# A change to a kernel

A Trainium2 kernel in Tile. Each change is traced through the code before it is run; then its result is given, and at the end why.

## The inputs

The reference program's inputs, by name, type and shape:

~~~text
x: float32 [4, 32, 128, 128]
L0_conv_norm1_w: float32 [1]
L0_conv_norm1_b: float32 [1]
L0_conv_Kcw: float32 [1, 32, 32, 17, 2]
L0_conv_Ksw: float32 [32, 1]
L0_conv_Qcw: float32 [1, 32, 32, 17, 2]
L0_conv_Qsw: float32 [32, 1]
L0_conv_Vcw: float32 [1, 32, 32, 17, 2]
L0_conv_Vsw: float32 [32, 1]
L0_conv_Pcw: float32 [32, 1, 64, 33, 2]
L0_conv_Psw: float32 [1, 32]
L0_conv_attn_w: float32 [1]
L0_conv_attn_b: float32 [1]
L0_conv_norm2_w: float32 [1]
L0_conv_norm2_b: float32 [1]
L0_conv_m0cw: float32 [1, 1, 64, 33, 2]
L0_conv_m0sw: float32 [1, 1]
L0_conv_m1cw: float32 [1, 1, 64, 33, 2]
L0_conv_m1sw: float32 [1, 1]
L0_conv_mon_w: float32 [1]
L0_conv_mon_b: float32 [1]
L1_attn_W1: float32 [256, 16]
L1_attn_b1: float32 [16]
L1_attn_w2: float32 [16, 1]
L1_attn_b2: float32 [1]
L1_ffn_router_w: float32 [128, 8]
L1_ffn_router_b: float32 [8]
L1_ffn_expert_w: float32 [8, 128, 128]
L1_ffn_expert_b: float32 [8, 128]
~~~

## The kernel

This version passes the check below. Parts that the changes do not touch are left out, as marked.

~~~python
import numpy as np
import concourse.bass as bass
import concourse.tile as tile
from concourse import mybir
from concourse.masks import make_identity
F32 = mybir.dt.float32
AF = mybir.ActivationFunctionType
ALU = mybir.AluOpType
AX = mybir.AxisListType
PSUM = bass.MemoryType.PSUM
P = 128
B, T, H, C = 4, 32, 128, 128
NH = 32
KX, KY = 64, 33
KA = 17
GI = 8
NPIX = H * C
A = 16
GROUP_SIZES = (6, 5, 5)
DSCALE = 128.0
NE = 8
IC = 1024
NB = IC // P
QC = 512
QB = QC // P
(N1W, N1B, AW, AB, N2W, N2B, MW, MB, S0, S1, B2) = range(11)
B1, W2, RB = 11, 27, 43
NSMALL = 51
def _constants():
    w = np.arange(P)
    kx = np.concatenate([np.arange(32), np.arange(-32, 0)])
    ky = np.arange(KY)
    th = 2 * np.pi / P
    c, s = np.cos(th * np.outer(w, kx)), np.sin(th * np.outer(w, kx))
    rows = np.concatenate([c, -s, -c], 1)
    inv_rows = np.concatenate([c.T, -s.T], 0)
    angle = th * np.outer(w, ky)
    cc, cs = np.cos(angle), np.sin(angle)
    cols1 = np.concatenate([cc[:, 32:33], cs, cc, -cs], 1) / NPIX
    cols2 = np.concatenate([0 * cc[:, :1], -cc, cs, cc], 1) / NPIX
    twice = np.where(ky == 0, 1.0, 2.0)[:, None]
    re, im = twice * cc.T, -twice * cs.T
    inv_cols = np.concatenate([re, im], 0)
    p = np.arange(P)
    same = (p[:, None] % 32 == np.arange(32)[None, :]).astype(np.float64)
    block = (p[:, None] // 32 == np.arange(4)[None, :]).astype(np.float64)
    eye = np.eye(32)
    comb = np.zeros((4, 32, 3, 32))
    comb[0, :, 0], comb[3, :, 0] = eye, -eye
    comb[1, :, 1], comb[2, :, 1] = eye, eye
    comb[:, :, 2] = -comb[:, :, 0]
    halves = np.concatenate([np.eye(64), np.eye(64)], 0)
    group = (p[:, None] // 4 == p[None, :] // 4) / (4.0 * NPIX / C * T)
    of_group = p[:, None] // 4 == np.arange(32)[None, :]
    by_p = np.concatenate(
        [rows, inv_rows, cols1, cols2, same, block, comb.reshape(P, 96), halves, group, of_group / 4],
        1,
    )
    return by_p.astype(np.float32), inv_cols.astype(np.float32)
NX = 1 + 3 * KY
NCONST = 192 + 128 + 2 * NX + 32 + 4 + 96 + 64 + P + 32
NM = KX * KY
NK = 13
def _signs():
    groups = []
    a = 0
    for m in GROUP_SIZES:
        s = np.zeros((A + 1, 2**m), np.float32)
        for n in range(2**m):
            for i in range(m):
                s[a + i, n] = -1.0 if n >> i & 1 else 1.0
        groups.append(s)
        a += m
    groups[0][A] = 1.0
    return np.concatenate(groups, 1)
def _inv_std(nc, small, out, var, eps, nhalf):
    n = out.shape[1]
    ve = small.tile([P, n], F32, name="ve", tag=f"ve{n}")
    nc.vector.tensor_scalar(ve, var, eps, None, ALU.add)
    nc.gpsimd.tensor_tensor(out, ve, nhalf.to_broadcast([P, n]), ALU.pow)
def layer0(
    tc, x, kcw, qcw, vcw, pcw, m0cw, m1cw, mcol0, heads, small_row, by_p, inv_cols, dram, x1
):
    nc = tc.nc
    pools = [tc.tile_pool(name="l0_const", bufs=1), tc.tile_pool(name="l0_ps", bufs=2, space=PSUM)]
    pools.append(tc.tile_pool(name="l0_x", bufs=2))
    const, ps, images = (p.__enter__() for p in pools)
    def load(b):
        xt = images.tile([P, T, C], F32, name=f"x_{b}", tag="x")
        for g in range(0, T, GI):
            eng = nc.sync if g % 16 == 0 else nc.scalar
            eng.dma_start(out=xt[:, g : g + GI], in_=x[b, g : g + GI].rearrange("t w c -> w t c"))
        return xt
    loaded = load(0)
    cst = const.tile([P, NCONST], F32, name="cst")
    nc.sync.dma_start(out=cst, in_=by_p)
    icol = const.tile([2 * KY, P], F32, name="icol")
    nc.sync.dma_start(out=icol, in_=inv_cols)
    at = [0]
    def columns(n):
        at[0] += n
        return cst[:, at[0] - n : at[0]]
    rows = columns(192)
    inv = columns(128)
    cols1, cols2 = columns(NX), columns(NX)
    same, block = columns(32), columns(4)
    comb, halves, group, of_group = columns(96), columns(64), columns(P), columns(32)
    par = const.tile([P, NSMALL], F32, name="par")
    nc.sync.dma_start(out=par, in_=small_row.partition_broadcast(P))
    ident = const.tile([P, P], F32, name="ident")
    make_identity(nc, ident)
    mean_w = const.tile([P, P], F32, name="mean_w")
    nc.vector.memset(mean_w, 0.5 / P)
    ones = const.tile([P, P], F32, name="ones")
    nc.vector.memset(ones, 1.0)
    mcw, energy, cross = [], [], []
    for n, src in enumerate((m0cw, m1cw)):
        t = const.tile([P, KY, 2], F32, name=f"mcw{n}_raw")
        m = const.tile([P, 2], F32, name=f"mcol{n}")
        for half in range(2):
            rows_h = slice(half * KX, (half + 1) * KX)
            nc.scalar.dma_start(out=t[rows_h], in_=src)
            nc.scalar.dma_start(out=m[rows_h], in_=mcol0[n])
        w = const.tile([P, 2, KY], F32, name=f"mcw{n}")
        nc.vector.tensor_copy(w, t.rearrange("p y r -> p r y"))
        mcw.append(w)
        sq = const.tile([P, 2, KY], F32, name=f"msq{n}")
        nc.vector.tensor_mul(sq, w, w)
        en = const.tile([P, KY], F32, name=f"energy{n}")
        nc.vector.tensor_tensor(en, sq[:, 0], sq[:, 1], ALU.add)
        lone = const.tile([P, 1], F32, name=f"lone{n}")
        nc.vector.tensor_scalar(lone, en[:, 0:1], 0.5, None, ALU.mult)
        nc.vector.tensor_scalar(en, en, 2.0, None, ALU.mult)
        h = const.tile([P, 2], F32, name=f"hermitian{n}")
        nc.vector.tensor_tensor(h[:, 0:1], w[:, 0, 0:1], m[:, 0:1], ALU.add)
        nc.vector.tensor_tensor(h[:, 1:2], w[:, 1, 0:1], m[:, 1:2], ALU.subtract)
        nc.vector.tensor_scalar(h, h, 0.5, None, ALU.mult)
        cr = const.tile([P, KY], F32, name=f"cross{n}")
        nc.vector.tensor_scalar(cr, w[:, 0], 2.0, None, ALU.mult)
        nc.vector.tensor_copy(cr[:, 0:1], h[:, 0:1])
        nc.vector.tensor_mul(h, h, h)
        nc.vector.tensor_tensor(en[:, 0:1], h[:, 0:1], h[:, 1:2], ALU.add)
        for r in (0, 64):
            nc.vector.tensor_copy(en[r + 32 : r + 33, 0:1], lone[r + 32 : r + 33])
            for v in (en, cr):
                nc.vector.memset(v[r : r + 1, 0:1], 0.0)
        energy.append(en)
        cross.append(cr)
    w_re = const.tile([P, KA, NH], F32, name="w_re")
    w_im = const.tile([P, KA, NH], F32, name="w_im")
    qk = const.tile([NH, NH], F32, name="qk")
    gb = const.tile([P, 2, 2, NM], F32, name="gb")
    hs = const.tile([NH, 4], F32, name="hs")
    nc.scalar.dma_start(out=hs, in_=heads)
    ks, qs, vs, psw = (hs[:, i : i + 1] for i in range(4))
    pv = const.tile([2 * NH, 1], F32, name="pv")
    nc.scalar.dma_start(out=pv[:NH], in_=heads[:, 2:3])
    nc.scalar.dma_start(out=pv[NH:], in_=heads[:, 2:3])
    psw2 = const.tile([2 * NH, 1], F32, name="psw2")
    nc.scalar.dma_start(out=psw2[:NH], in_=heads[:, 3:4])
    nc.scalar.dma_start(out=psw2[NH:], in_=heads[:, 3:4])
    nc.vector.tensor_mul(pv, pv, psw2)
    with tc.tile_pool(name="l0_prep", bufs=1) as prep:
        def padded(src, name):
            raw = prep.tile([NH, 32, KA, 2], F32, name=f"{name}_raw")
            nc.sync.dma_start(out=raw, in_=src)
            out = []
            for ri in range(2):
                t = prep.tile([NH, KX, KA], F32, name=f"{name}_{ri}")
                nc.gpsimd.memset(t, 0.0)
                nc.vector.tensor_copy(t[:, 0:16, :], raw[:, 0:16, :, ri])
                nc.vector.tensor_copy(t[:, 48:64, :], raw[:, 16:32, :, ri])
                c0 = prep.tile([NH, KX], F32, name=f"{name}_c0_{ri}")
                nc.vector.tensor_copy(c0, t[:, :, 0])
                op = ALU.add if ri == 0 else ALU.subtract
                nc.vector.tensor_tensor(t[:, 1:, 0], c0[:, 1:], c0[:, :0:-1], op)
                nc.vector.tensor_scalar(t[:, 1:, 0], t[:, 1:, 0], 0.5, None, ALU.mult)
                if ri == 1:
                    nc.vector.memset(t[:, 0:1, 0], 0.0)
                out.append(t)
            return out
        k_re, k_im = padded(kcw, "k")
        q_re, q_im = padded(qcw, "q")
        v_re, v_im = padded(vcw, "v")
        nc.vector.tensor_scalar(k_re, k_re, ks, None, ALU.add)
        nc.vector.tensor_scalar(q_re, q_re, qs, None, ALU.add)
        t1 = prep.tile([NH, KX, KA], F32, name="t1")
        t2 = prep.tile([NH, KX, KA], F32, name="t2")
        wd = prep.tile([NH, KA, 2, KX], F32, name="wd")
        for part, (a, b, c, d, op) in enumerate(
            (
                (q_re, k_re, q_im, k_im, ALU.add),
                (q_im, k_re, q_re, k_im, ALU.subtract),
            )
        ):
            nc.vector.tensor_mul(t1, a, b)
            nc.vector.tensor_mul(t2, c, d)
            nc.vector.tensor_tensor(t1, t1, t2, op)
            for half in range(2):
                view = wd[:, :, half, :].rearrange("n y x -> n x y")
                nc.vector.tensor_scalar(view, t1, 128.0, None, ALU.mult)
            nc.vector.tensor_scalar(wd[:, 0], wd[:, 0], 0.5, None, ALU.mult)
            dst = (w_re, w_im)[part]
            for y0 in range(0, KA, 16):
                n = min(16, KA - y0)
                pt = ps.tile([P, 16, NH], F32, name="pt", tag="a")
                for y in range(n):
                    nc.tensor.transpose(
                        pt[:, y, :],
                        wd[:, y0 + y].rearrange("n h x -> n (h x)"),
                        ident[:NH, :NH],
                    )
                nc.vector.tensor_copy(dst[:, y0 : y0 + n], pt[:, :n])
        nc.vector.memset(w_re[96:97, 0], 0.0)
        qk1 = prep.tile([NH, 1], F32, name="qk1")
        nc.vector.tensor_scalar(qk1, qs, ks, 128.0, ALU.mult, ALU.mult)
        qkd = prep.tile([NH, NH], F32, name="qkd")
        nc.vector.tensor_scalar(qkd, ident[:NH, :NH], qk1, None, ALU.mult)
        ones_n = prep.tile([NH, NH], F32, name="ones_n")
        nc.vector.memset(ones_n, 1.0)
        pq = ps.tile([NH, NH], F32, name="pq", tag="a")
        nc.tensor.matmul(pq, ones_n, qkd, start=True, stop=True)
        nc.vector.tensor_copy(qk, pq)
        pw = prep.tile([NH, KX, KY, 2], F32, name="pw")
        nc.sync.dma_start(out=pw, in_=pcw)
        p1 = prep.tile([NH, KX, KA], F32, name="p1")
        nc.vector.tensor_scalar(p1, pw[:, :, :KA, 0], psw, None, ALU.add)
        gd = dram.tile([2, NH, NM], F32, name="gd")
        for ri, (b, d, op) in enumerate(
            ((v_re, v_im, ALU.subtract), (v_im, v_re, ALU.add))
        ):
            g = prep.tile([NH, KX, KY], F32, name=f"g{ri}")
            nc.vector.tensor_scalar(g, pw[:, :, :, ri], vs, None, ALU.mult)
            nc.vector.tensor_mul(t1, p1, b)
            nc.vector.tensor_mul(t2, pw[:, :, :KA, 1], d)
            nc.vector.tensor_tensor(t1, t1, t2, op)
            nc.vector.tensor_tensor(g[:, :, :KA], g[:, :, :KA], t1, ALU.add)
            nc.sync.dma_start(out=gd[ri], in_=g.rearrange("n x y -> n (x y)"))
            for k in range(2):
                for s in range(8):
                    eng = nc.scalar if s % 2 else nc.sync
                    eng.dma_start(
                        out=gb[16 * s : 16 * s + 16, k, ri], in_=gd[ri, 16 * k : 16 * k + 16]
                    )
    work = [
        tc.tile_pool(name="l0_big", bufs=1),
        tc.tile_pool(name="l0_grp", bufs=2),
        tc.tile_pool(name="l0_small", bufs=1),
    ]
    big, grp, small = (p.__enter__() for p in work)
    pools += work
    flip = [0]
    def evacuate(out, in_):
        flip[0] ^= 1
        if flip[0]:
            nc.scalar.copy(out, in_)
        else:
            nc.vector.tensor_copy(out, in_)
    def per_image(name):
        return small.tile([P, T], F32, name=name, tag=name)
    def scalars(op, name, a, b):
        out = per_image(name)
        if isinstance(b, float) or b.shape[1] == 1:
            nc.vector.tensor_scalar(out, a, b, None, op)
        else:
            nc.vector.tensor_tensor(out, a, b, op)
        return out
    def inv_std(name, var, n=T):
        ve, r, t = (one(f"{name}{k}", n) for k in ("_ve", "", "_t"))
        nc.vector.tensor_scalar(ve, var, 1e-5, None, ALU.add)
        nc.scalar.activation(r, ve, AF.Ln)
        nc.scalar.activation(r, r, AF.Exp, scale=-0.5)
        nc.vector.tensor_mul(t, r, r)
        nc.vector.tensor_mul(t, t, ve)
        nc.vector.tensor_scalar(t, t, -0.5, 1.5, ALU.mult, ALU.add)
        nc.vector.tensor_mul(r, r, t)
        return r, ve
    def stats(name, st):
        pk = small.tile([P, 2, T], F32, name="pk", tag="pk")
        sq = small.tile([P, T, 2], F32, name="pk_sq", tag="pk_sq")
        nc.vector.tensor_tensor(pk[:, 0], st[:, :, 1], st[:, :, 4], ALU.add)
        nc.vector.tensor_tensor(pk[:, 1], st[:, :, 2], st[:, :, 5], ALU.add)
        nc.vector.tensor_mul(sq, st[:, :, 1::3], st[:, :, 1::3])
        nc.vector.scalar_tensor_tensor(
            pk[:, 1], pk[:, 1], 1.0 / 64, sq[:, :, 0], ALU.mult, ALU.add
        )
        nc.vector.tensor_tensor(pk[:, 1], pk[:, 1], sq[:, :, 1], ALU.add)
        m = ps.tile([P, 2, T], F32, name="m", tag="wide")
        nc.tensor.matmul(m, mean_w, pk, start=True, stop=True)
        mean, var = per_image(f"{name}_mean"), per_image(f"{name}_var")
        nc.vector.tensor_copy(mean, m[:, 0])
        nc.vector.tensor_mul(var, mean, mean)
        nc.vector.tensor_tensor(var, m[:, 1], var, ALU.subtract)
        return mean, var
    def forward(images, c1, c2, take, change=None):
        n = c1.shape[1]
        z = grp.tile([P, GI, 192], F32, name="z", tag="z")
        for k in range(0, GI, 2):
            pz = ps.tile([P, 2, 192], F32, name="pz", tag="a")
            for j in range(2):
                nc.tensor.matmul(pz[:, j], images[k + j], rows, start=True, stop=True)
            evacuate(z[:, k : k + 2], pz)
        if change is not None:
            change(z)
        for k in range(0, GI, 4):
            px = ps.tile([P, 4, n], F32, name="px", tag="b")
            for j in range(4):
                nc.tensor.matmul(px[:, j], z[:, k + j, :P], c1, start=True, stop=False)
                nc.tensor.matmul(px[:, j], z[:, k + j, 64:], c2, start=False, stop=True)
            take(k, px)
    def inverse(spec, take):
        for k in range(0, GI, 4):
            pv2 = ps.tile([2 * KY, 4, P], F32, name="pv2", tag="a")
            for j in range(4):
                nc.tensor.matmul(pv2[:, j], spec[:, k + j], inv, start=True, stop=True)
            v = grp.tile([2 * KY, 4, P], F32, name="v", tag="v", bufs=3)
            evacuate(v, pv2)
            four = ps.tile([P, 4, C], F32, name="four", tag="b")
            for j in range(4):
                nc.tensor.matmul(four[:, j], v[:, j], icol, start=True, stop=True)
            take(k, four)
    def logarithms():
        tc.keep_in_program_order(nc.scalar.preload_act_table_set("natural_log_exp_and_others"))
    logarithms()
    GROUPS = range(0, T, GI)
    def sums(name, matrix, src):
        m = ps.tile(list(src.shape), F32, name=name, tag="wide")
        nc.tensor.matmul(m, matrix, src, start=True, stop=True)
        return m
    def one(name, n=1):
        return small.tile([P, n], F32, name=name, tag=name)
    def image_sums(b, xt):
        s12 = ps.tile([P, 2, T], F32, name="s12", tag="wide")
        for g in GROUPS:
            xx2 = grp.tile([P, GI, C], F32, name="xx2", tag="pr", bufs=6)
            nc.scalar.activation(xx2, xt[:, g : g + GI], AF.Square)
            for t in range(GI):
                for k, src in enumerate((xt[:, g + t], xx2[:, t])):
                    nc.tensor.matmul(
                        s12[:, k, g + t : g + t + 1], src, ones[:, 0:1], start=True, stop=True
                    )
        sv = small.tile([P, 2, T], F32, name="sv", tag="sv")
        nc.vector.tensor_copy(sv, s12)
        tot = one("tot", 2)
        nc.vector.tensor_reduce(tot, sv, AX.X, ALU.add)
        mg = sums("mg", group, tot)
        gm = one("gm")
        nc.vector.tensor_copy(gm, mg[:, 0:1])
        gv = one("gv")
        nc.vector.tensor_mul(gv, gm, gm)
        nc.vector.tensor_tensor(gv, mg[:, 1:2], gv, ALU.subtract)
        gr, _ = inv_std("gn_r", gv, 1)
        gs = one("gs")
        nc.vector.tensor_mul(gs, gm, gr)
        both = small.tile([P, 2, 32], F32, name="both", tag="both")
        nc.vector.tensor_scalar(both[:, 0], of_group, gr, None, ALU.mult)
        nc.vector.tensor_scalar(both[:, 1], of_group, gs, -1.0, ALU.mult, ALU.mult)
        by_group = small.tile([P, 2, 32], F32, name="by_group", tag="by_group")
        nc.vector.tensor_copy(by_group, sums("bg", ones, both))
        n = 1 + 2 * KY
        colg = small.tile([P, 2, n], F32, name="colg", tag="colg")
        nc.vector.tensor_scalar(colg[:, 0], cols1[:, :n], gr, None, ALU.mult)
        nc.vector.tensor_scalar(colg[:, 1], cols2[:, :n], gr, None, ALU.mult)
        m128 = one("m128")
        nc.vector.tensor_scalar(m128, gm, 128.0, None, ALU.mult)
        gs128 = one("gs128")
        nc.vector.tensor_scalar(gs128, gs, 128.0, None, ALU.mult)
        gg = one("gg")
        nc.vector.tensor_mul(gg, gs, gs128)
        gr2 = one("gr2")
        nc.vector.tensor_mul(gr2, gr, gr)
        grs = one("grs")
        nc.vector.tensor_scalar(grs, gs, gr, -2.0, ALU.mult, ALU.mult)
        y12 = small.tile([P, 2, T], F32, name="y12", tag="y12")
        nc.vector.tensor_scalar(y12[:, 0], sv[:, 0], gr, gs128, ALU.mult, ALU.subtract)
        nc.vector.tensor_scalar(y12[:, 1], sv[:, 1], gr2, gg, ALU.mult, ALU.add)
        nc.vector.scalar_tensor_tensor(
            y12[:, 1], sv[:, 0], grs, y12[:, 1], ALU.mult, ALU.add
        )
        nc.vector.tensor_scalar(y12, y12, 1.0 / NPIX, None, ALU.mult)
        my = sums("my", ones, y12)
        ym, yv = per_image("ym"), per_image("yv")
        nc.vector.tensor_copy(ym, my[:, 0])
        nc.vector.tensor_mul(yv, ym, ym)
        nc.vector.tensor_tensor(yv, my[:, 1], yv, ALU.subtract)
        yr, _ = inv_std("n1_r", yv)
        ysc = scalars(ALU.mult, "n1_s", yr, par[:, N1W : N1W + 1])
        return by_group, colg, m128, ysc
    normed = image_sums(0, loaded)
    for b in range(B):
        xt = loaded
        by_group, colg, m128, ysc = normed
        if b + 1 < B:
            loaded = load(b + 1)
        n = 1 + 2 * KY
        xx = big.tile([P, T, n], F32, name=f"xx_{b}", tag="xx")
        for g in GROUPS:
            def scaled(k, px):
                i = slice(g + k, g + k + 4)
                nc.vector.tensor_tensor(
                    xx[:, i], px, ysc[:, i].unsqueeze(2).to_broadcast([P, 4, n]), ALU.mult
                )
            def less_mean(z):
                nc.vector.tensor_scalar(z[:, :, 0], z[:, :, 0], m128, None, ALU.subtract)
                nc.vector.tensor_scalar(z[:, :, P], z[:, :, P], m128, None, ALU.add)
            forward([xt[:, g + t] for t in range(GI)], colg[:, 0], colg[:, 1], scaled, less_mean)
        def xi_of(yy):
            return xx[:, :, 1 + yy]
        def xf_of(yy):
            return xx[:, :, 1 + KY + yy]
        nc.vector.tensor_copy(xf_of(0)[0:1], par[0:1, N1B : N1B + 1].to_broadcast([1, T]))
        nc.vector.tensor_copy(xi_of(0)[64:65], par[64:65, N1B : N1B + 1].to_broadcast([1, T]))
        nc.vector.tensor_copy(xx[32:33, :, 0], xf_of(32)[32:33])
        nc.vector.memset(xx[96:97, :, 0], 0.0)
        xs = per_image("xs")
        nc.vector.tensor_copy(xs, xx[:, :, 0])
        xd = dram.tile([T, 2, KX, KY], F32, name=f"xd_{b}")
        for part in range(2):
            nc.sync.dma_start(
                out=xd[:, part].rearrange("t x y -> x t y"),
                in_=xx[64 * part : 64 * part + 64, :, 1 + KY :],
            )
        xm = big.tile([P, 2 * KA, T], F32, name=f"xm_{b}", tag="rs")
        xp = ps.tile([P, KA, T], F32, name="xp", tag="wide")
        for k, y0 in enumerate((1 + KY, 1)):
            nc.scalar.copy(
                xm[:, k * KA : (k + 1) * KA], xx[:, :, y0 : y0 + KA].rearrange("p t y -> p y t")
            )
        for y0, n in ((0, 16), (16, 1)):
            nc.scalar.copy(xp[:, y0 : y0 + n], xm[:, y0 : y0 + n])
        tt = [P, T, T]
        so = ps.tile([T, T], F32, name="so", tag="wide")
        xh = per_image("xh")
        nc.vector.tensor_scalar(xh, xs, 0.5, None, ALU.mult)
        for yy in range(KA, 32):
            nc.tensor.matmul(so, xf_of(yy), xf_of(yy), start=yy == KA, stop=False)
        nc.tensor.matmul(so, xh, xs, start=False, stop=True)
        sod = grp.tile([T, T, T], F32, name="sod", tag="pr", bufs=6)
        nc.vector.tensor_tensor(
            sod,
            ident[:T, :T].unsqueeze(2).to_broadcast([T, T, T]),
            so.unsqueeze(1).to_broadcast([T, T, T]),
            ALU.mult,
        )
        sp = ps.tile([P, T, 16], F32, name="sp", tag="b")
        for yy in range(KA):
            xs_p = xp[:, yy].unsqueeze(2).to_broadcast(tt)
            xs_s = xm[:, yy].unsqueeze(2).to_broadcast(tt)
            pa = grp.tile(tt, F32, name="pa", tag="pr", bufs=6)
            pb = grp.tile(tt, F32, name="pb", tag="pr", bufs=6)
            for k, t in enumerate((pa, pb)):
                other = xm[:, k * KA + yy].unsqueeze(1).to_broadcast(tt)
                if k == 0 or yy % 3 == 2:
                    nc.vector.tensor_tensor(t, xs_p, other, ALU.mult)
                else:
                    nc.gpsimd.tensor_tensor(t, xs_s, other, ALU.mult)
            for j, (wt, pp, h) in enumerate(
                (w, p, h) for w, p in ((w_re, pa), (w_im, pb)) for h in range(2)
            ):
                nc.tensor.matmul(
                    sp[32 * j : 32 * j + 32],
                    wt[:, yy],
                    pp[:, :, 16 * h : 16 * h + 16],
                    start=yy == 0,
                    stop=yy == KA - 1,
                )
        spt = grp.tile([P, T, 16], F32, name="spt", tag="v", bufs=3)
        nc.scalar.copy(spt, sp)
        nn = [2 * NH, T, 16]
        sc = ps.tile(nn, F32, name="sc", tag="wide")
        for h in range(2):
            nc.tensor.matmul(
                sc[32 * h : 32 * h + 32],
                qk,
                sod[:, :, 16 * h : 16 * h + 16],
                start=True,
                stop=False,
            )
            nc.tensor.matmul(
                sc[32 * h : 32 * h + 32],
                halves[:, 32 * h : 32 * h + 32],
                spt,
                start=False,
                stop=True,
            )
        ph = grp.tile(nn, F32, name="ph", tag="pr", bufs=6)
        mx = small.tile([2 * NH, 16], F32, name="mx", tag="mx")
        nc.vector.tensor_reduce(mx, sc.rearrange("n s t -> n t s"), AX.X, ALU.max)
        nc.vector.tensor_tensor(ph, sc, mx.unsqueeze(1).to_broadcast(nn), ALU.subtract)
        nc.scalar.activation(ph, ph, AF.Exp)
        sm = small.tile([2 * NH, 16], F32, name="sm", tag="mx")
        nc.vector.tensor_reduce(sm, ph.rearrange("n s t -> n t s"), AX.X, ALU.add)
        nc.vector.reciprocal(sm, sm)
        nc.vector.tensor_tensor(ph, ph, sm.unsqueeze(1).to_broadcast(nn), ALU.mult)
        prd = dram.tile([2, T, 16, T], F32, name=f"prd_{b}")
        pr = big.tile([P, 4, 2, T], F32, name=f"pr_{b}", tag="prob")
        for k in range(2):
            for h in range(2):
                eng = nc.scalar if h else nc.sync
                p0 = 32 * h + 16 * k
                eng.dma_start(
                    out=prd[k, :, :, 16 * h : 16 * h + 16].rearrange("s n t -> n s t"),
                    in_=ph[p0 : p0 + 16],
                )
            eng = nc.scalar if k else nc.sync
            eng.dma_start(
                out=pr[:, :, k], in_=prd[k].rearrange("(i s) n t -> (s n) i t", i=4)
            )
        cp = per_image("cp")
        sel = scalars(ALU.mult, "sel", same, ysc)
        for h in range(2):
            r = slice(32 * h, 32 * h + 32)
            cm = ps.tile([P, T, 16], F32, name="cm", tag="a")
            nc.tensor.matmul(cm, pv[r].to_broadcast([NH, P]), ph[r], start=True, stop=True)
            cd = grp.tile([P, T, 16], F32, name="cd", tag="v", bufs=3)
            nc.vector.tensor_tensor(cd, cm, sel.unsqueeze(2).to_broadcast([P, T, 16]), ALU.mult)
            nc.vector.tensor_reduce(
                cp[:, 16 * h : 16 * h + 16], cd.rearrange("p s t -> p t s"), AX.X, ALU.add
            )
        nc.vector.tensor_add(cp, cp, same)
        bd = small.tile([P, 4, T], F32, name="bd", tag="bd")
        nc.vector.tensor_tensor(
            bd,
            block.unsqueeze(2).to_broadcast([P, 4, T]),
            cp.unsqueeze(1).to_broadcast([P, 4, T]),
            ALU.mult,
        )
        q = big.tile([P, T, C], F32, name=f"q_{b}", tag="q")
        def skips(c0):
            px = ps.tile([P, 4, P], F32, name="pxt", tag="a")
            for k in range(4):
                for j in range(4):
                    nc.tensor.matmul(
                        px[32 * j : 32 * j + 32, k],
                        xt[:, :, c0 + 4 * k + j],
                        ident,
                        start=True,
                        stop=True,
                    )
            xq = grp.tile([P, 4, P], F32, name="xq", tag="v", bufs=3)
            for k in range(4):
                g = c0 // 4 + k
# ... lines 543 to 549 left out
            sk = ps.tile([P, 16, T], F32, name="sk", tag="b")
            for k in range(4):
                nc.tensor.matmul(
                    sk[:, 4 * k : 4 * k + 4], xq[:, k], bd, start=True, stop=True
                )
            nc.scalar.copy(q[:, :, c0 : c0 + 16], sk.rearrange("w c t -> w t c"))
        rs = big.tile([P, KX, KY], F32, name=f"rs_{b}", tag="rs")
        at_c = 0
        for x0 in range(0, KX, NK):
            nk = min(NK, KX - x0)
            m = nk * KY
            po = ps.tile([P, NK * KY], F32, name="po", tag="a")[:, :m]
            for i in range(4):
                xb = grp.tile([P, 2, NK * KY], F32, name="xb", tag="xb", bufs=4)[:, :, :m]
# ... lines 564 to 571 left out
                xw = ps.tile([P, 2, 512], F32, name="xw", tag="wide")[:, :, :m]
                for r in range(2):
                    nc.scalar.copy(xw[:, r], xb[:, r])
                for k in range(2):
                    for ri in range(2):
                        u = grp.tile([P, 2, NK * KY], F32, name="u", tag="pr", bufs=6)[:, :, :m]
# ... lines 578 to 591 left out
                if i % 2 and at_c < C:
                    skips(at_c)
                    at_c += 16
            nc.scalar.copy(rs[:, x0 : x0 + nk].rearrange("p x y -> p (x y)"), po)
        yf = big.tile([P, T, 2, KY], F32, name=f"yf_{b}", tag="spec")
        for y0 in range(0, KY, 8):
            n = min(8, KY - y0)
            py = ps.tile([P, 8, 2, T], F32, name="py", tag="b")
# ... lines 600 to 609 left out
        st = grp.tile([P, T, 6], F32, name="st", tag="st")
        for g in GROUPS:
            def add_p(k, four):
                i = slice(g + k, g + k + 4)
                nc.vector.tensor_tensor(q[:, i], q[:, i], four, ALU.add)
                for t in range(g + k, g + k + 4):
                    nc.vector.bn_stats(st[:, t], q[:, t])
            inverse(yf[:, g : g + GI].rearrange("p t r y -> p t (r y)"), add_p)
        qm, qv = stats("q", st)
        qr, _ = inv_std("q_r", qv)
# ... lines 620 to 624 left out
        nc.vector.tensor_scalar(r2, r2, par[:, N2W : N2W + 1], None, ALU.mult)
        xr = xt
        def add_attention(g):
            for t in range(g, g + GI):
                nc.vector.scalar_tensor_tensor(
                    xr[:, t], q[:, t], ra[:, t : t + 1], xr[:, t], ALU.mult, ALU.add
                )
        def spectra(layer, src):
            w = mcw[layer]
            spec = big.tile([P, T, 2 * KY], F32, name="spec", tag="spec")
            sq = big.tile([P, T, KY], F32, name="sqx", tag="rs")
            shape = [P, 4, 2, KY]
            def over_modes(ri):
                return w[:, ri].unsqueeze(1).unsqueeze(1).to_broadcast(shape)
            def halves(t):
                return t.rearrange("p t (r y) -> p t r y", r=2)
            for g in GROUPS:
                def weighted(k, px):
                    i = slice(g + k, g + k + 4)
                    part = grp.tile([P, 4, 2 * KY], F32, name="part", tag="part", bufs=3)
                    nc.scalar.activation(sq[:, i], px[:, :, KY : 2 * KY], AF.Square)
                    nc.vector.tensor_tensor(
                        halves(spec[:, i]), halves(px[:, :, KY:]), over_modes(0), ALU.mult
                    )
                    nc.vector.tensor_tensor(
                        halves(part), halves(px[:, :, : 2 * KY]), over_modes(1), ALU.mult
                    )
                    nc.gpsimd.tensor_tensor(spec[:, i], spec[:, i], part, ALU.add)
                forward([src[:, g + t] for t in range(GI)], cols1[:, 1:], cols2[:, 1:], weighted)
            nc.vector.memset(spec[0:1, :, 0], 0.0)
            return spec, sq
        def weighed(name, sq, weights):
            t = big.tile([P, T, KY], F32, name="wsq", tag="xx")
            nc.vector.tensor_tensor(
                t, sq, weights.unsqueeze(1).to_broadcast([P, T, KY]), ALU.mult
            )
            s = per_image(f"{name}_s")
            nc.vector.tensor_reduce(s, t, AX.X, ALU.add)
            m = ps.tile([P, T], F32, name="ms", tag="wide")
            nc.tensor.matmul(m, ones, s, start=True, stop=True)
            out = per_image(name)
            nc.vector.tensor_copy(out, m)
            return out
# ... lines 668 to 678 left out
        gl = big.tile([P, T, C], F32, name=f"g_{b}", tag="y")
        st = grp.tile([P, T, 6], F32, name="st", tag="st")
        for g in GROUPS:
            def gelu(k, four):
                for j in range(4):
# ... lines 684 to 694 left out
                    nc.vector.bn_stats(st[:, t], gl[:, t])
            inverse(spec[:, g : g + GI], gelu)
            add_attention(g)
        logarithms()
# ... lines 699 to 722 left out
        for g in GROUPS:
            i = slice(g, g + GI)
            for t in range(g, g + GI):
                nc.scalar.activation(
                    gl[:, t],
# ... lines 728 to 733 left out
            def last(k, four):
                for j in range(4):
                    t = g + k + j
                    nc.vector.scalar_tensor_tensor(
                        xr[:, t], four[:, j], c3[:, t : t + 1], xr[:, t], ALU.mult, ALU.add
                    )
# ... lines 740 to 743 left out
def layer1(tc, x1, w1t_in, signs, vec17, expert_w, expert_b, router_w, small_row, out):
    nc = tc.nc
    nblk = T
    pools = [
        tc.tile_pool(name="l1_const", bufs=1),
        tc.tile_pool(name="l1_keys", bufs=2),
        tc.tile_pool(name="l1_work", bufs=2),
        tc.tile_pool(name="l1_small", bufs=2),
        tc.tile_pool(name="l1_ps", bufs=1, space=PSUM),
    ]
    const, keys, work, small, ps = (p.__enter__() for p in pools)
    tc.keep_in_program_order(nc.scalar.preload_act_table_set("natural_log_exp_and_others"))
    ident = const.tile([P, P], F32, name="ident1")
    make_identity(nc, ident)
    par = const.tile([P, NSMALL], F32, name="par1")
    nc.sync.dma_start(out=par, in_=small_row.partition_broadcast(P))
    nhalf = const.tile([P, 1], F32, name="nhalf1")
    nc.vector.memset(nhalf, -0.5)
    wr = const.tile([P, NE], F32, name="wr")
    nc.sync.dma_start(out=wr, in_=router_w)
    we = const.tile([P, NE, C], F32, name="we")
    nc.scalar.dma_start(out=we, in_=expert_w.rearrange("e d c -> d e c"))
    ebd = const.tile([NB * NE, NB, C], F32, name="ebd")
# ... lines 767 to 769 left out
    later = const.tile([P, P], F32, name="later")
# ... lines 771 to 780 left out
    rank = const.tile([P, NE], F32, name="rank")
    for e in range(NE):
        nc.vector.memset(rank[:, e : e + 1], float(NE - e))
    centre = const.tile([P, P + 1], F32, name="centre")
    nc.vector.tensor_scalar(centre[:, :P], ident, 1.0 / C, None, ALU.subtract)
    nc.vector.memset(centre[:, P:], 1.0 / C)
    def misc(name):
        return ps.tile([P, 512], F32, name=name, tag="m")
    sg = const.tile([A + 1, P], F32, name="sg")
    nc.sync.dma_start(out=sg, in_=signs)
    w1t = const.tile([A, 2, P], F32, name="w1t")
    nc.sync.dma_start(out=w1t, in_=w1t_in)
    v17 = const.tile([A + 1, 2], F32, name="v17")
    nc.sync.dma_start(out=v17, in_=vec17)
    mq, mk = (const.tile([P, P], F32, name=n) for n in ("mq", "mk"))
# ... lines 796 to 801 left out
    sgv = const.tile([P, 2], F32, name="sgv")
    nc.vector.tensor_copy(sgv, pv[:, :2])
    kbias = sgv[:, 0:1]
    kmul = const.tile([P, 1], F32, name="kmul")
    nc.vector.tensor_scalar(kmul, sgv[:, 1:2], 1.0 / DSCALE, None, ALU.mult)
    def norm_pieces(src, dst):
        st = small.tile([P, NB, 6], F32, name="st", tag="ln_st")
        mv = small.tile([P, NB, 2], F32, name="mv", tag="ln_mv")
        r = small.tile([P, NB], F32, name="r", tag="ln_r")
        def stats(k0):
            for k in range(k0, k0 + 4):
                nc.vector.bn_stats(st[:, k], src[:, k])
        def scale():
            for k in range(NB):
                nc.vector.bn_aggr(mv[:, k], st[:, k])
            _inv_std(nc, small, r, mv[:, :, 1], 1e-5, nhalf)
        def apply(k0):
            for k in range(k0, k0 + 4):
                nc.vector.tensor_scalar(
                    dst[:, k], src[:, k], mv[:, k, 0:1], r[:, k : k + 1], ALU.subtract, ALU.mult
                )
        return [
# ... lines 824 to 828 left out
        ]
    def transpose_half(src, xt, h):
        pt = misc("pt")
        for j in range(4):
            nc.tensor.transpose(pt[:, j * P : (j + 1) * P], src[:, 4 * h + j, :], ident)
        nc.vector.tensor_copy(xt[:, h * 512 : (h + 1) * 512], pt)
    def prepare(b, i0, own):
        kx, ke, kf = own
        xc = work.tile([P, NB, C], F32, name="xc", tag="xc", bufs=5)
        nc.sync.dma_start(out=xc, in_=x1[b, i0 : i0 + NB].rearrange("t w c -> w t c"))
        xn = work.tile([P, NB, C], F32, name="xn", tag="xn", bufs=1)
        xt = work.tile([P, IC], F32, name="xt", tag="xt", bufs=1)
        qe, qf = (work.tile([P, IC], F32, name=n, tag=n) for n in ("qe", "qf"))
        def exchange(dst, src):
            nc.sync.dma_start(out=dst[:64], in_=src[64:])
            nc.sync.dma_start(out=dst[64:], in_=src[:64])
        def plus_one():
            nc.gpsimd.tensor_scalar(kx[:, i0 : i0 + NB], xn, 1.0, None, ALU.add)
        def as_keys(h):
            i = slice(i0 * P + h * 512, i0 * P + (h + 1) * 512)
            pz = misc("pz")
            nc.tensor.matmul(pz, mk, xt[:, h * 512 : (h + 1) * 512], start=True, stop=True)
            nc.scalar.activation(ke[:, i], pz, AF.Exp, bias=kbias)
            ks = work.tile([P, 512], F32, name="ks", tag="ks", bufs=1)
            nc.vector.tensor_scalar(ks, ke[:, i], kmul, None, ALU.mult)
            exchange(kf[:, i], ks)
        def as_queries(h):
            i = slice(h * 512, (h + 1) * 512)
            pz = misc("pz")
            nc.tensor.matmul(pz, mq, xt[:, i], start=True, stop=True)
            nc.scalar.activation(qe[:, i], pz, AF.Exp)
            exchange(qf[:, i], qe[:, i])
        norm = norm_pieces(xc, xn)
        pieces = [(False, lambda: None)] * 2 + norm[:4]
        pieces.append((True, lambda: (norm[4][1](), transpose_half(xn, xt, 0))))
        pieces.append((True, lambda: (plus_one(), transpose_half(xn, xt, 1))))
        for h in range(2):
            pieces.append((True, lambda h=h: as_keys(h)))
            pieces.append((True, lambda h=h: as_queries(h)))
        return xc, (qe, qf), pieces
    def finish(b, i0, xc, att):
        fe = [P, NB, NE]
        def over_e(t):
            return t.unsqueeze(2).to_broadcast(fe)
        def stat(tag):
            return small.tile([P, NB], F32, name=tag, tag=tag, bufs=1)
        def attention(k0):
# ... lines 876 to 881 left out
            rden = small.tile([P, 2, 1], F32, name="rden", tag="rden")
# ... lines 883 to 888 left out
        x2 = work.tile([P, NB, C], F32, name="x2", tag="x2", bufs=1)
        x2t = work.tile([P, IC], F32, name="x2t", tag="x2t", bufs=1)
        pb, hot1, hot2, v, wgt = (
            small.tile(fe, F32, name=n, tag=n, bufs=1) for n in ("pb", "hot1", "hot2", "hot_v", "wgt")
        )
        top1, top2, vm, w1 = (stat(n) for n in ("top1", "top2", "vm", "w1"))
        wt = small.tile([NB * NE, P], F32, name="wt", tag="wt", bufs=1)
        def logits():
            pl = misc("pl")[:, : NB * NE].rearrange("p (k e) -> p k e", e=NE)
            for k in range(NB):
                nc.tensor.matmul(pl[:, k], x2t[:, k * P : (k + 1) * P], wr, start=True, stop=True)
            nc.vector.tensor_tensor(
                pb, pl, par[:, RB : RB + NE].unsqueeze(1).to_broadcast(fe), ALU.add
            )
        def greatest(top, hot):
            nc.vector.tensor_reduce(top, pb, AX.X, ALU.max)
            nc.vector.tensor_tensor(v, pb, over_e(top), ALU.is_equal)
            nc.vector.tensor_tensor(v, v, rank.unsqueeze(1).to_broadcast(fe), ALU.mult)
            nc.vector.tensor_reduce(vm, v, AX.X, ALU.max)
            nc.vector.tensor_tensor(hot, v, over_e(vm), ALU.is_equal)
        def first():
            greatest(top1, hot1)
            nc.vector.scalar_tensor_tensor(pb, hot1, -1e30, pb, ALU.mult, ALU.add)
        def second():
            greatest(top2, hot2)
            nc.vector.tensor_tensor(top2, top2, top1, ALU.subtract)
            nc.scalar.activation(top2, top2, AF.Exp)
        def weights():
            nc.vector.tensor_scalar(w1, top2, 1.0, None, ALU.add)
            nc.vector.reciprocal(w1, w1)
            nc.vector.tensor_tensor(top2, top2, w1, ALU.mult)
            nc.vector.tensor_tensor(hot1, hot1, over_e(w1), ALU.mult)
            nc.vector.tensor_tensor(hot2, hot2, over_e(top2), ALU.mult)
            nc.vector.tensor_add(wgt, hot1, hot2)
        def weights_t():
            pw = misc("pw")[: NB * NE, :P]
            nc.tensor.transpose(pw, wgt.rearrange("p k e -> p (k e)"), ident)
            nc.vector.tensor_copy(wt, pw)
        def biases(k0):
            pe = misc("pe").rearrange("p (k c) -> p k c", c=C)
            nc.tensor.matmul(pe, wt, ebd[:, k0 : k0 + 4], start=True, stop=True)
            nc.vector.tensor_tensor(xc[:, k0 : k0 + 4], xc[:, k0 : k0 + 4], pe, ALU.add)
        def experts(k, e0):
# ... lines 932 to 935 left out
            xe = work.tile([P, 4, C], F32, name="xe", tag="xe")
# ... lines 937 to 955 left out
    units = []
    for c, (b, i0) in enumerate(chunks):
        for h in range(2):
            last = i0 + h * QB + QB - 1
# ... lines 960 to 962 left out
    sums = {}
    live = {}
    def begin(c):
        b, i0 = chunks[c]
        if i0 == 0:
            own = (keys.tile([P, nblk, C], F32, name=f"kx_{b}", tag="kx"),) + tuple(
                keys.tile([P, nblk * P], F32, name=f"{n}_{b}", tag=n) for n in ("ke", "kf")
            )
        else:
            own = state[c - 1][0]
        xc, qs, pieces = prepare(b, i0, own)
        state[c] = (own, xc, qs)
        return pieces
    def operands(u, part):
        c, h, jb, lo, _ = units[u]
        k, q = state[c][0][1 + part], state[c][2][part]
        j = slice(jb * P, (jb + 1) * P)
        i = slice(h * QC + lo, (h + 1) * QC)
        for g, r0, n in ((0, 0, 64), (1, 64, 32), (2, 96, 32)):
            r0 = (r0 + 64 * part) % P
            yield g, k[r0 : r0 + n, j], q[r0 : r0 + n, i]
    def products(u):
        todo = []
        if u < len(units):
            d = ps.tile([P, 3, 512], F32, name="d", tag="d")
            live[u, "d"] = d
            todo.append([(d[:, g, units[u][3] :], g, k, q) for g, k, q in operands(u, 0)])
        if 0 <= u - 1 < len(units):
            n = ps.tile([P, 1, 512], F32, name="n0", tag="n0"), ps.tile(
# ... lines 992 to 1001 left out
    def attend(u):
        c, h, jb, lo, is_last = units[u]
        kx = state[c][0][0]
        if jb == 0:
            sums[c, h] = ps.tile([P, 512], F32, name="po", tag="o")
# ... lines 1007 to 1011 left out
        if is_last:
            att = work.tile([P, QC], F32, name="att", tag="att", bufs=5)
# ... lines 1014 to 1023 left out
    with tc.manual_schedule():
        for u in range(len(units) + 4):
            products(u)
            if u < len(units):
                lo = units[u][3]
                r = work.tile([P, 3, QC], F32, name="r", tag="r", bufs=3)
# ... lines 1030 to 1032 left out
            if 0 <= u - 1 < len(units):
                v = u - 1
                lo = units[v][3]
                r, n = live.pop((v, "r")), live.pop((v, "n"))
                for g, part in ((slice(0, 1), n[0]), (slice(1, 3), n[1])):
                    nc.vector.tensor_tensor(r[:, g, lo:], part[:, :, lo:], r[:, g, lo:], ALU.mult)
                e = work.tile([P, QC], F32, name="e", tag="e", bufs=5)
# ... lines 1040 to 1082 left out
def kernel(**inputs):
# ... lines 1084 to 1088 left out
    row = [l0[k] for k in ("norm1_w", "norm1_b", "attn_w", "attn_b", "norm2_w", "norm2_b")]
# ... lines 1090 to 1120 left out
    t = {
        k[3:]: nc.dram_tensor(k, v.shape, mybir.dt.from_np(v.dtype), kind="ExternalInput").ap()
        for k, v in arrays.items()
    }
    out = nc.dram_tensor("out", (B, T, H, C), F32, kind="ExternalOutput").ap()
    with tile.TileContext(nc) as tc, tc.tile_pool(
        name="dram", bufs=1, space=bass.MemoryType.DRAM
    ) as dram:
        x1 = dram.tile([B, T, H, C], F32, name="x1")
# ... lines 1130 to 1145 left out
~~~

## The check

Each version is built for the chip and then run in the instruction-level simulator with its race detector on. The run must end, and the outputs must be finite and agree with the reference within bounds. A version can fail by a data race, a semaphore race, a deadlock, NaN or inf, wrong values, a read of memory that it has not written, or a refusal by the build. The simulator fills memory that was never written with NaN and refuses most reads of bytes that still belong to an earlier tile. Tile gives a tile its slot at its first write; tiles of one tag take their slots in the order in which the code first writes them, while other ready work may be reordered; a deadlock over slots is found when the kernel is built. The race detector takes semaphore waits and drains, with what follows from them, as order. Queue order serves between TensorE's matmuls and transposes, except in the row-tile case below; on another engine it does not order a compute instruction's write after an earlier compute instruction's read, whatever the distance. It also counts as data races, when nothing orders them, two engines on one PSUM bank and 32-partition quadrant, reads included; two matmuls from different row tiles of one tiling mode into one bank and quadrant; and two Pool instructions in which different Q7 cores both read or both write the same 16 partitions, the cores being counted from each operand's start partition. A wait on an engine's compute instruction covers its earlier compute instructions. Most reads of SBUF or PSUM bytes last written under another tensor's name are refused, padding included.

## Change 1, to the kernel above

~~~diff
--- before.py
+++ after.py
@@ -111,6 +111,9 @@
     make_identity(nc, ident)
     mean_w = const.tile([P, P], F32, name="mean_w")
     nc.vector.memset(mean_w, 0.5 / P)
+    one_of_8 = const.tile([P, 39], F32, name="one_of_8")
+    nc.vector.memset(one_of_8, 0.0)
+    nc.vector.memset(one_of_8[:, 7:8], 1.0)
     ones = const.tile([P, P], F32, name="ones")
     nc.vector.memset(ones, 1.0)
     mcw, energy, cross = [], [], []
@@ -330,15 +333,27 @@
     def one(name, n=1):
         return small.tile([P, n], F32, name=name, tag=name)
     def image_sums(b, xt):
-        s12 = ps.tile([P, 2, T], F32, name="s12", tag="wide")
+        rows8 = ps.tile([64, 4, C], F32, name="rows8", tag="wide")
         for g in GROUPS:
             xx2 = grp.tile([P, GI, C], F32, name="xx2", tag="pr", bufs=6)
             nc.scalar.activation(xx2, xt[:, g : g + GI], AF.Square)
-            for t in range(GI):
-                for k, src in enumerate((xt[:, g + t], xx2[:, t])):
+            for h in range(2):
+                m = g // 4 + h
+                for k, src in enumerate((xt[:, 4 * m : 4 * m + 4], xx2[:, 4 * h : 4 * h + 4])):
                     nc.tensor.matmul(
-                        s12[:, k, g + t : g + t + 1], src, ones[:, 0:1], start=True, stop=True
+                        rows8[32 * k : 32 * k + 32],
+                        one_of_8[:, 7 - m : 39 - m],
+                        src,
+                        start=m == 0,
+                        stop=m == 7,
                     )
+        ev = grp.tile([64, 4, C], F32, name="ev", tag="v", bufs=3)
+        nc.scalar.copy(ev, rows8)
+        s12 = ps.tile([P, 2, T], F32, name="s12", tag="wide")
+        for j in range(4):
+            for k in range(2):
+                r = slice(32 * k, 32 * k + 8)
+                nc.tensor.matmul(s12[:, k, j::4], ev[r, j], ident[r, r], start=True, stop=True)
         sv = small.tile([P, 2, T], F32, name="sv", tag="sv")
         nc.vector.tensor_copy(sv, s12)
         tot = one("tot", 2)
~~~

### Trace

**Step 1. The diff, hunk by hunk.**
- Hunk 1 adds `one_of_8`, [128, 39] fp32 in `l0_const`, with two VectorE memsets: 0 everywhere, then 1 in column 7.
- Hunk 2a replaces the PSUM tile `s12` at the head of `image_sums` by `rows8`, [64, 4, 128] fp32, tag "wide", 2048 bytes per partition, one bank.
- Hunk 2b replaces 64 one-column matmuls by 16 accumulating matmuls, `m = g // 4 + h`, into `rows8[32k : 32k+32]`.
- Hunk 2c adds `ev`, [64, 4, 128] in `grp`, tag "v", written by ScalarE from `rows8`.
- Hunk 2d allocates `s12` afterwards (tag "wide") and fills it with 8 matmuls, `s12[:, k, j::4]` from `ev[r, j]` and `ident[r, r]`, where `r = slice(32k, 32k+8)`.

**Step 2. `one_of_8` and the selector.** Both memsets come before the first read, and Tile tracks the write-after-write on the tile. VectorE neighbours are the memsets of `mean_w` and `ones`, other tiles. The slice `7 - m : 39 - m` is 32 wide: m=0 gives 7:39, m=4 gives 3:35, m=7 gives 0:32, all inside 39 columns. Column 7 sits at slice index 7 − (7 − m) = m. So output row m receives the sum over w of `src`, and the other 31 rows receive 0. The growth is 160 bytes per partition (156, padded to a multiple of 32); no space sum is needed.

**Step 3. The first loop by hand.**
- g=0: m=0, 1; `xt[:, 0:4]`, `xt[:, 4:8]`; `xx2[:, 0:4]`, `xx2[:, 4:8]`.
- g=16: m=4, 5; images 16..19 and 20..23.
- g=24: m=6, 7; images 24..31.

For `xx2`, index 4h+j is image g+4h+j = 4m+j, which matches `xt`. The moving operand is [128, 4, 128], 512 columns, exactly one bank of output. Operands are SBUF, the output is PSUM fp32 starting at partition 0 or 32, a legal column tile. `xt` is written by `load` before the call, for every b.

**Step 4. Do the two accumulation groups clear each other's bits?** k=0 writes partitions 0..31 and k=1 partitions 32..63 of one bank. Both carry `start=m == 0`. The Trainium skill, "PSUM — Partial Sum Buffer", states that a first matmul clears the written-bits of its bank only on the quadrants it writes, and that groups in different quadrants of one bank are independent. M=32 is exactly one quadrant each. At m=0 all 32×512 elements are overwritten, then m=1..7 add. Both matmuls contract over 128 partitions, so they share one row tile and differ only in column tile. Result: `rows8[32k+m, j, c]` is the sum over w of image 4m+j (k=0) or of its square (k=1), and every byte of `rows8` is written.

**Step 5. `ev`.** `nc.scalar.copy(ev, rows8)` reads 64 partitions of PSUM, all written at m=0, after the m=7 matmuls by the tile dependency. ScalarE may read PSUM and write SBUF. The size is 2048 bytes per partition, equal to `v` [66, 4, 128] and `xq` [128, 4, 128], and `bufs=3` agrees with the tag. The ScalarE instruction before it is the last `Square` into `xx2`, a different tile. `ev` is fully written under its own name before any read.

**Step 6. Slots of tag "wide".** The pool has `bufs=2`. In the first call, `rows8` takes one slot; `s12` takes the other at its first matmul; `rows8` is released after the copy; `mg` follows once a slot is free. No tile waits on a slot held by its own consumer. The later calls to `image_sums` are in lines left out, so which "wide" tiles are live there is not traced. The tag size is set by `xw` [128, 2, 512], two banks, and does not grow.

**Step 7. Values of the second stage.** For k, j: lhsT is `ev[32k : 32k+8, j]`, [8, 128]; rhs is `ident[r, r]`, an 8×8 identity at the same start partition. The output is [128, 8] with `out[c, m] = ev[32k+m, j, c]`, stored at t = j + 4m. For j=0 the columns are 0, 4, …, 28; for j=3 they are 3, 7, …, 31. That is the sum for image 4m+j at column 4m+j, the same quantity the old code produced. All 64 columns get written. Each `start=True` clears bits and leaves data, and nothing accumulates here, so the arithmetic agrees.

**Step 8. Where do those eight matmuls land, and from which row tiles?** `s12` is [128, 2, 32] fp32: 256 bytes per partition, k=0 at bytes 0..127 and k=1 at bytes 128..255 of the same bank. Each output spans 128 partitions, so all four quadrants. The Trainium skill, "TensorE: Matmul & The Clock Gate", states that the row position of a matmul comes from the start partition of its SBUF operands. k=0 starts at partition 0, k=1 at partition 32. Both have K=8 and M=128, so they are one tiling mode with row tiles 0 and 1.

Issue order: (j0, row 0), (j0, row 32), (j1, row 0), (j1, row 32), …, (j3, row 32). Every neighbouring pair crosses row tiles into the same bank and the same quadrants.

**Step 9. Does anything order them?** All eight are TensorE instructions writing disjoint columns of one tile. Their inputs, `ev` and `ident`, are complete before the first one; a wait on ScalarE's copy orders the matmuls after the copy, not after each other. Tile gives two TensorE instructions on one bank queue order only, and the check does not accept queue order across row tiles. No drain, wait or read by another engine stands between the k=0 and k=1 matmuls. The Trainium skill, "PSUM — Partial Sum Buffer", states that different row tiles may not reach the same bank at once, that software must synchronise them, and that disjoint columns do not help. The pair (j=0, k=0) and (j=0, k=1) is therefore an unordered conflict on every schedule.

The passing code handles the like case differently: the `cm` matmuls read `pv[r]` and `ph[r]` from partitions 0 and 32, and each h allocates its own `cm` tile. The new loop puts both row tiles into the single `s12`.

**Step 10. Remaining places.** The removed matmuls carried only Tile-made waits on `xt`, `xx2` and `ones`; the new matmuls regain those on `xt` and `xx2`. `ones` is still used by `sums`. `nc.vector.tensor_copy(sv, s12)` waits on TensorE's last write, which covers the earlier ones. A strided fp32 PSUM output is described as slower, with bits set on the addressed columns, and breaks no printed rule. No semaphore is written by hand.

**Step 11. Weighing.** Indices, accumulation bits, written bytes and space close in steps 2 to 7. The fault that remains is in steps 8 and 9: matmuls from row tiles 0 and 32 write one bank and the same quadrants of `s12` with queue order alone. It is met in the first call, `image_sums(0, loaded)`, before the batch loop. A slot deadlock in the unprinted calls is possible only and has no support in the printed lines. The forecast is a data race reported on `s12`.

Verdict before the run: it fails with a data race (chance of passing: 7 in 100).

### Result

The version failed with a data race.

~~~text
PsumBankConflict: PSUM bank conflict (core 0): PE WRITE(s12_381) and the earlier PE WRITE(s12_381) both use PSUM bank 4, partitions 0-31, and nothing orders them: the earlier instruction is PE instruction #61 and engine PE is only synchronized with PE instructions through #57. PSUM collision: two Tensor Engine matmuls from different row tiles (stationary operands at SBUF partitions 0 and 32, tiling mode 32x128) write the same PSUM bank quadrant (partitions 0-127 and 0-127) without ordering. The PE array runs different row tiles of one tiling mode concurrently; on trn2 this is NRT error 1004 (PSUM_COLLISION) at 4 or more fp32 columns per matmul and silently wrong sums at 1-2 columns.
Prior Instruction I-382 :  PE Matmult wait:S[Activation_49]>=7 out=[dt.float32@s12_381_set:[[64, 128], [4, 8]]] in=[dt.float32@ident_78_set:[[128, 8], [1, 8]], dt.float32@ev_379_set:[[512, 8], [1, 128]]] start_tensor_calc=True stop_tensor_calc=True tile_size=(32, 128) tile_position=(0, 0) 
Current Instruction I-383 :  PE Matmult out=[dt.float32@s12_381_set+32:[[64, 128], [4, 8]]] in=[dt.float32@ident_78_set+4128:[[128, 8], [1, 8]], dt.float32@ev_379_set+16384:[[512, 8], [1, 128]]] start_tensor_calc=True stop_tensor_calc=True tile_size=(32, 128) tile_position=(32, 0) 
~~~

## Trying a fix

Steps 8 and 9 found this: I-382 (k=0, `tile_position=(0, 0)`) and I-383 (k=1, `(32, 0)`) write `s12` in bank 4 from stationary partitions 0 and 32. PE is synchronized only through #57, short of #61. One shared row tile supplies the order.

~~~diff
--- before.py
+++ after.py
@@ -354,5 +354,5 @@
             for k in range(2):
                 r = slice(32 * k, 32 * k + 8)
-                nc.tensor.matmul(s12[:, k, j::4], ev[r, j], ident[r, r], start=True, stop=True)
+                nc.tensor.matmul(s12[:, k, j::4], ev[:, j], ident[:64, r], start=True, stop=True)
         sv = small.tile([P, 2, T], F32, name="sv", tag="sv")
         nc.vector.tensor_copy(sv, s12)
~~~

All eight matmuls now contract over partitions 0 to 63, so they share one row tile and queue order serves. `ident[:64, r]` picks row 32k+m; the other rows of `ev` are written and finite, and add zero. No space is added. What remains is a fault hidden so far, in the later calls of `image_sums`, whose places are not printed. That risk weighs little. Chance of passing: 90 in 100.

The patched version passed the check.

The run confirms that `ident[:64, r]` closes the conflict and that no slot deadlock stood behind it; the patched version was not run on a chip. The patch cures the fault: all eight matmuls use one row tile. It adds no wait and keeps every part of the change except the 8-row contraction, which becomes 64 rows, and with it the overlap of the two row tiles. A separate PSUM tile for each k could also serve.

## Why change 1 failed

Different row tiles of one tiling mode may not write one bank and quadrant at once, and software must order them. The rule comes from the message and from the page cited in step 9. Before the change every matmul into `s12` contracted over all 128 partitions, so one row tile wrote the bank and queue order served. Each new matmul writes 8 columns, so by both sources trn2 would raise error 1004 (not run on a chip).

The trace in hindsight. The verdict's forecast was right, and steps 8 and 9 decided it. Step 6 left the later `image_sums` calls untraced because their lines are left out, and step 11 kept a slot deadlock as possible. The failing version was built and reached the simulator, so the build found none. The patched version keeps `one_of_8`, `rows8`, `ev` and the strided output, and its pass agrees with steps 2 to 5 and with the column placement of step 7 in the simulator.

To carry over. When new matmuls take their operands from different start partitions (here 0 and 32) at the same tile size, work out the bank and quadrants of each output. Where row tiles share a bank and quadrant with nothing to order them, disjoint columns still collide, so use one row tile for all of them, give each row tile its own bank, or add an explicit order.
